# Layer norm, multi-head attention and top-1 expert layer with residual sum

A Trainium2 kernel in raw Bass, and a series of changes to it. Each change is traced through the code, then its result is given.

The kernel normalises 2,048 tokens of width 128, runs 16 attention heads in 8 pairs over 4 query blocks each, adds a top-1 expert layer of 8 experts, and sums both with the input and a bias in `Y`. It is written directly for the engines: each engine runs `first`, then block 0, a loop of 3 turns with 8 blocks each, 7 further blocks and `last`, for `NB = 32` blocks of 16 key steps. In a block the tensor engine forms scores in `SB`, the products for the row maxima in `MB` and the output in `OB`, while the bank `XB` is passed among all the smaller products by `take_spare`. ScalarE takes exponentials and copies, VectorE and Pool each sum the exponentials of one head, and SP moves data. Explicit semaphores order the engines against each other and, outside the tensor engine's own sequence, dependent instructions on one engine as well.

## The inputs

The reference program's inputs, by name, type and shape:

~~~text
L0_attn_x: float32 [1, 2048, 128]
L0_attn_Wq: float32 [128, 1024]
L0_attn_Wk: float32 [128, 1024]
L0_attn_Wv: float32 [128, 1024]
L0_attn_Wo: float32 [1024, 128]
L0_attn_bo: float32 [128]
L0_ffn_router_w: float32 [8, 128]
L0_ffn_expert_fc: float32 [8, 128, 512]
L0_ffn_expert_proj: float32 [8, 128, 512]
~~~

## The kernel

This version passes the check below.

~~~python
from contextlib import ExitStack
import numpy as np
import concourse.bass as bass
from concourse import mybir
F32 = mybir.dt.float32
F32R = mybir.dt.float32r
U32 = mybir.dt.uint32
I32 = mybir.dt.int32
ALU = mybir.AluOpType
ACT = mybir.ActivationFunctionType
AX = mybir.AxisListType
S, D, H, DH = 2048, 128, 16, 64
E, HD = 8, 512
P = 128
NT = S // P
QB = 512
JB = S // QB
TB = QB // P
PAIRS = H // 2
NB = PAIRS * JB
NC = HD // P
SCALE = DH ** -0.5
EPS = 1e-5
class Lin:
    def __init__(self, off, coef=0, i=None):
        self.off, self.coef, self.i = off, (coef if i is not None else 0), i
    def __add__(self, k):
        return Lin(self.off + k, self.coef, self.i)
    def __sub__(self, k):
        return self + (-k)
    def __floordiv__(self, k):
        assert self.coef % k == 0
        return Lin(self.off // k, self.coef // k, self.i)
    def __mod__(self, k):
        assert self.coef % k == 0
        return self.off % k
    def place(self, a, r=0):
        v = a * self.off + r
        return v if self.i is None else self.i * (a * self.coef) + v
    def times(self, a, r=0):
        assert self.i is None or a * self.off + r >= 1
        return self.place(a, r)
def wait(eng, sem, value):
    if isinstance(value, int) and value <= 0:
        return
    eng.wait_ge(sem, value)
def address(eng, value):
    return value if isinstance(value, int) else eng.snap(value)
LEAD = 4
UNITS = 16
RING = 4
AT_DEN, AT_KV, AT_Q, AT_WO, AT_NM, AT_T = 2, (4, 6), 8, 10, 12, 13
AT_TOK, AT_UP, AT_DOWN = 5, 7, 12
LOOP = 8
TURNS = (NB - 1) // LOOP
TILES = LOOP * TURNS
assert TILES >= NT + E - 1
AT_LOGIT, AT_RANK = 2, 5
BACK = (4, 5, 6, 7)
def layer(nc, x, wq, wk, wv, wo, bo, router_wT, fc, projT, out):
    with ExitStack() as ctx:
        def sb(name, shape, dt=F32):
            return ctx.enter_context(nc.sbuf_tensor(name, shape, dt))
        def sem(name):
            return ctx.enter_context(nc.semaphore(name))
        def bank(name, n=1):
            return ctx.enter_context(nc.psum_tensor(name, [P, n * QB], F32))
        Y = sb("Y", [P, NT, D])
        xT, xhi, xlo = sb("xT", [P, S]), sb("xhi", [P, S], F32R), sb("xlo", [P, S], F32R)
        ident, ones = sb("ident", [P, P]), sb("ones", [P, P])
        own = [slice(0, DH), slice(DH, P)]
        other = [slice(DH, P), slice(0, DH)]
        maxrow = [slice(DH, DH + 1), slice(0, 1)]
        K1, K2 = ([[sb(f"{n}_{k}{h}", [P, S], F32R) for h in range(2)] for k in range(2)] for n in ("K1", "K2"))
        Q1, Q2 = ([[sb(f"{n}_{k}{h}", [P, QB], F32R) for h in range(2)] for k in range(JB)] for n in ("Q1", "Q2"))
        V = [sb(f"V{k}", [P, NT, P]) for k in range(2)]
        qhi, qlo, khi, klo = (sb(n, [P, QB], F32R) for n in ("qhi", "qlo", "khi", "klo"))
        wraw = [sb(f"wraw{k}", [P, 3, P]) for k in range(2)]
        whi = [sb(f"whi{k}", [P, 2, P], F32R) for k in range(2)]
        wlo = [sb(f"wlo{k}", [P, 2, P], F32R) for k in range(2)]
        wo_s = [sb(f"wo{k}", [P, D]) for k in range(2)]
        EX = [[sb(f"ex{h}{k}", [P, QB]) for k in range(RING)] for h in range(2)]
        acc = [[sb(f"acc{h}{k}", [P, QB]) for k in range(2)] for h in range(2)]
        xn = V[1]
        mean, var, std, rstd = (sb(n_, [P, NT]) for n_ in ("mean", "var", "std", "rstd"))
        bob, eps = sb("bob", [P, D]), sb("eps", [P, 1])
        rw = sb("rw", [P, E])
        pick, mask, total, cum, place = (sb(n_, [P, E, NT]) for n_ in ("pick", "mask", "total", "cum", "place"))
        top, slot = sb("top", [P, NT]), sb("slot", [P, NT], U32)
        tiles_of, end, start_ = (sb(n_, [P, E]) for n_ in ("tiles_of", "end", "start"))
        past, owner, owner_i = sb("past", [P, TILES, E]), sb("owner", [P, TILES]), sb("owner_i", [P, TILES], I32)
        before_p, gate = sb("before_p", [P, P]), sb("gate", [P, E, NT])
        falling, tokens_in, tile_no, one_e = (
            sb(n_, [P, k]) for n_, k in (("falling", E), ("tokens_in", NT), ("tile_no", TILES), ("one_e", E)))
        tok, tokT, w1, w2 = sb("tok", [P, D]), sb("tokT", [P, P]), sb("w1", [P, HD]), sb("w2", [P, NC, D])
        up, hid, res = sb("up", [P, NC * P]), sb("hid", [P, NC * P]), sb("res", [P, D])
        sorted_x = nc.dram_tensor("sorted_x", (TILES * P, D), F32, kind="Internal").ap()
        sorted_y = nc.dram_tensor("sorted_y", (TILES * P, D), F32, kind="Internal").ap()
        osb, rd, on = sb("osb", [P, QB]), sb("rd", [P, QB]), sb("on", [P, QB])
        mx, nm = sb("mx", [P, 2, UNITS]), sb("nm", [P, 2, UNITS // 2])
        mrow = sb("mrow", [UNITS // 2, P], F32R)
        MB = [bank(f"MB{k}", 2) for k in range(2)]
        SB = [bank(f"SB{h}") for h in range(2)]
        OB, XB = bank("OB"), bank("XB")
        t_s, t_m, t_pv, t_q, t_k, t_v, t_den, t_wo, t_nm = (
            sem(f"t_{n}") for n in ("s", "m", "pv", "q", "k", "v", "den", "wo", "nm"))
        a_e, a_o, a_q, a_k, a_w, a_v, a_nm = (sem(f"a_{n}") for n in ("e", "o", "q", "k", "w", "v", "nm"))
        v_m, v_nm, v_q, v_k, v_w, v_a, v_rd, v_y = (
            sem(f"v_{n}") for n in ("m", "nm", "q", "k", "w", "a", "rd", "y"))
        g_a, g_on, g_c = sem("g_a"), sem("g_on"), sem("g_c")
        d_x, d_c = [sem(f"d_x{j}") for j in range(JB)], sem("d_c")
        v_ln, v_xc, v_xn, a_sq, a_std, t_x, a_x, a_hi, v_lo, g_y, g_i = (
            sem(n_) for n_ in ("v_ln", "v_xc", "v_xn", "a_sq", "a_std", "t_x", "a_x", "a_hi", "v_lo", "g_y", "g_i"))
        d_zero, t_lg, t_rk, v_r, v_mask, v_slot, v_own, d_sort = (
            sem(n_) for n_ in ("d_zero", "t_lg", "t_rk", "v_r", "v_mask", "v_slot", "v_own", "d_sort"))
        d_tile, t_tok, t_up, t_down, a_tok, a_up, a_res, g_hid, d_res, d_back, v_back = (
            sem(n_) for n_ in ("d_tile", "t_tok", "t_up", "t_down", "a_tok", "a_up", "a_res", "g_hid", "d_res", "d_back", "v_back"))
        d_q, d_nm = ([sem(f"d_{n}{k}") for k in range(JB)] for n in ("q", "nm"))
        d_k, d_w, d_wo = ([sem(f"d_{n}{k}") for k in range(2)] for n in ("k", "w", "wo"))
        d_out = sem("d_out")
        QD, KD = 6 * 16, 6 * 16
        def unit(n, kt):
            g = UNITS + kt + LEAD
            return n + g // UNITS, g % UNITS
        def added(n, kt):
            return n.times(NT - 1, max(kt, 1))
        def kv_jobs(n):
            j = n % JB
            return [("k" if j < 2 else "v", n // JB + 1, 2 * (j % 2) + c) for c in range(2)]
        def schedule(eng, first, block, last):
            first()
            block(Lin(0))
            with eng.Fori(0, TURNS) as i:
                for b in range(1, LOOP + 1):
                    block(Lin(b, LOOP, i))
            for n in range(1 + LOOP * TURNS, NB):
                block(Lin(n))
            last()
        def before(n, limit):
            return n.i is not None or n.off < limit
        def q_ready(eng, m):
            wait(eng, d_q[m % JB], (m // JB).times(QD, QD))
        BETWEEN = {1: ("v", 0), 3: ("v", 1), 5: ("v", 2), 7: ("v", 3), 9: ("q", 1), 12: ("q", 2)}
        START = [SB[0], SB[1], OB, XB]
        def k_ready(eng, pair):
            wait(eng, d_k[pair % 2], (pair // 2).times(JB * KD, JB * KD))
        def chunk(a, j):
            return a[:, j * TB:(j + 1) * TB, :]
        def over(a, n):
            return a.unsqueeze(2).to_broadcast([P, a.shape[1], n])
        def under(a, n):
            return a.unsqueeze(1).to_broadcast([P, n, a.shape[1]])
        def has_tile(n):
            return n.i is not None or 0 < n.off <= TILES
        with nc.Block() as block:
            @block.sync
            def _(sp):
                def load_w(pair):
                    k, cols = pair % 2, bass.ds(address(sp, pair.place(P)), P)
                    wait(sp, t_v, pair.times(JB, -JB))
                    for n, w in enumerate((wq, wk, wv)):
                        sp.dma_start(wraw[k][:, n, :], w[:, cols]).then_inc(d_w[k], 16)
                def load_wo(pair):
                    rows = bass.ds(address(sp, pair.place(P)), P)
                    if pair.i is not None or pair.off:
                        wait(sp, t_wo, pair.times(JB, 1 - JB))
                    sp.dma_start(wo_s[pair % 2][:, :], wo[rows, :]).then_inc(d_wo[pair % 2], 16)
                def copy(dst, src, s):
                    sp.dma_start(dst.bitcast(F32), src.bitcast(F32)).then_inc(s, 16)
                def spread_q(m):
                    k = m % JB
                    wait(sp, v_q, m.times(1, 1))
                    for h in range(2):
                        copy(Q1[k][h][own[h], :], qhi[own[h], :], d_q[k])
                        copy(Q2[k][h][own[h], :], qhi[own[h], :], d_q[k])
                        copy(Q1[k][h][other[h], :], qlo[own[h], :], d_q[k])
                def spread_k(pair, c):
                    k, q = pair % 2, slice(c * QB, (c + 1) * QB)
                    wait(sp, v_k, pair.times(JB, c + 1))
                    for h in range(2):
                        copy(K1[k][h][own[h], q], khi[own[h], :], d_k[k])
                        copy(K1[k][h][other[h], q], khi[own[h], :], d_k[k])
                        copy(K2[k][h][own[h], q], klo[own[h], :], d_k[k])
                def place_max(m):
                    k = m % JB
                    wait(sp, a_nm, m.times(1, 1))
                    wait(sp, g_c, 1)
                    for h in range(2):
                        copy(Q2[k][h][maxrow[h], :], mrow[h * TB:(h + 1) * TB, :], d_nm[k])
                def load_tile(r):
                    e = sp.value_load(owner_i[0:1, bass.ds(r.place(1), 1)], min_val=0, max_val=E - 1)
                    sp.dma_start(tok[:, :], sorted_x[bass.ds(r.place(P), P), :]).then_inc(d_tile, 16)
                    sp.dma_start(w1[:, :], fc[bass.ds(e, 1), :, :].rearrange("e d h -> d (e h)")).then_inc(d_tile, 16)
                    sp.dma_start(w2[:, :, :], projT[bass.ds(e, 1), :, :].rearrange("e (c p) d -> p (e c) d", p=P))\
                      .then_inc(d_tile, 16)
                def store_tile(r):
                    wait(sp, a_res, r.times(1, 1))
                    sp.dma_start(sorted_y[bass.ds(r.place(P), P), :], res[:, :]).then_inc(d_res, 16)
                def first():
                    xv = x.rearrange("o (t p) d -> p (o t) d", p=P)
                    for j in range(JB):
                        sp.dma_start(chunk(Y, j), chunk(xv, j)).then_inc(d_x[j], 16)
                    load_w(Lin(0))
                    sp.dma_start(rw[:, :], router_wT).then_inc(d_c, 16)
                    sp.dma_start(bob[:, :], bo.rearrange("(o d) -> o d", o=1).to_broadcast([P, D])).then_inc(d_c, 16)
                    load_w(Lin(1))
                    load_wo(Lin(0))
                    sp.wait_ge(g_i, 1)
                    sp.dma_start(sorted_x.rearrange("(r p) d -> p r d", p=P), under(res[:, :], TILES)).then_inc(d_res, 16)
                    for c in range(JB):
                        spread_k(Lin(0), c)
                    for m in range(3):
                        spread_q(Lin(m))
                    place_max(Lin(0))
                def one(n):
                    pair = n // JB
                    if has_tile(n):
                        sp.wait_ge(d_sort, 16 * NT)
                        sp.wait_ge(v_own, 1)
                        load_tile(n - 1)
                    if before(n, NB - JB):
                        for kind, p, c in kv_jobs(n):
                            if kind == "k":
                                spread_k(p, c)
                    if n % JB == 1:
                        if before(n, NB - 2 * JB):
                            load_w(pair + 2)
                    if before(n, NB - 3):
                        spread_q(n + 3)
                    if n % JB == 1 and before(n, NB - JB):
                        load_wo(pair + 1)
                    if has_tile(n):
                        store_tile(n - 1)
                    if before(n, NB - 1):
                        place_max(n + 1)
                def last():
                    ov = out.rearrange("o (t p) d -> p (o t) d", p=P)
                    for j in range(JB):
                        sp.wait_ge(v_y, NB - JB + j + 1)
                        sp.dma_start(ov[:, j * TB:(j + 1) * TB, :], Y[:, j * TB:(j + 1) * TB, :]).then_inc(d_out, 16)
                    sp.wait_ge(d_out, 16 * JB)
                schedule(sp, first, one, last)
            @block.gpsimd
            def _(pool):
                def add(n, kt):
                    a = acc[1][n % 2]
                    wait(pool, a_e, n.times(2 * NT, 2 * kt + 2))
                    if kt == 1:
                        src = EX[1][0]
                    else:
                        wait(pool, g_a, n.times(NT - 1, kt - 1))
                        src = a
                    pool.tensor_tensor(a[:, :], src[:, :], EX[1][kt % RING][:, :], ALU.add).then_inc(g_a, 1)
                def normalise(n):
                    wait(pool, v_rd, n.times(1, 1))
                    wait(pool, a_o, n.times(1, 1))
                    pool.tensor_tensor(on[:, :], osb[:, :], rd[:, :], ALU.mult).then_inc(g_on, 1)
                def square(r):
                    wait(pool, a_up, r.times(1, 1))
                    pool.tensor_tensor(hid[:, :], up[:, :], up[:, :], ALU.mult).then_inc(g_hid, 1)
                def indexed(k):
                    return bass.IndirectOffsetOnAxis(ap=slot[:, k:k + 1], axis=0)
                def sort_tokens(ks):
                    pool.wait_ge(v_slot, 1)
                    pool.wait_ge(d_res, 16)
                    for k in ks:
                        pool.indirect_dma_start(sorted_x, indexed(k), xn[:, k, :], None).then_inc(d_sort, 16)
                def fetch_results(ks):
                    pool.wait_ge(d_res, 16 * (TILES + 1))
                    pool.wait_ge(t_pv, NT * (NB - JB))
                    for k in ks:
                        pool.indirect_dma_start(V[0][:, k, :], None, sorted_y, indexed(k)).then_inc(d_back, 16)
                def first():
                    pool.memset(res[:, :], 0.0).then_inc(g_i, 1)
                    pool.memset(eps[:, :], EPS).then_inc(g_i, 1)
                    pool.memset(ident[:, :], 0.0).then_inc(g_i, 1)
                    pool.wait_ge(g_i, 3)
                    pool.affine_select(out=ident[:, :], in_=ident[:, :], compare_op=ALU.not_equal, fill=1.0,
                                       base=0, pattern=[[-1, P]], channel_multiplier=1).then_inc(g_i, 1)
                    pool.memset(ones[:, :], 1.0).then_inc(g_i, 1)
                    pool.wait_ge(g_i, 5)
                    pool.affine_select(out=before_p[:, :], in_=ones[:, :], compare_op=ALU.is_gt, fill=0.0,
                                       base=0, pattern=[[1, P]], channel_multiplier=-1)
                    pool.memset(one_e[:, :], 1.0)
                    pool.memset(gate[:, :, 1:NT], 1.0)
                    pool.memset(gate[:, :, 0:1], 0.0)
                    for a, n, step, base in ((falling, E, -1, E), (tokens_in, NT, P, 0), (tile_no, TILES, 1, 0)):
                        ins = pool.iota(a[:, :], [[step, n]], base=base, channel_multiplier=0,
                                        allow_small_or_imprecise_dtypes=True)
                    ins.then_inc(g_i, 1)
                    pool.wait_ge(g_i, 6)
                    ins = []
                    for h in range(2):
                        for k in range(2):
                            pool.memset(K2[k][h][other[h], :].bitcast(F32), 0.0)
                        for k in range(JB):
                            ins.append(pool.memset(Q2[k][h][other[h], :].bitcast(F32), 0.0))
                    ins[-1].then_inc(g_c, 1)
                    pool.wait_ge(g_c, 1)
                    for h in range(2):
                        for k in range(2):
                            ins = pool.memset(K2[k][h][maxrow[h], :].bitcast(F32), 1.0)
                    ins.then_inc(g_c, 1)
                    pool.wait_ge(g_c, 2)
                    pool.wait_ge(d_c, 32)
                    for j in range(JB):
                        pool.wait_ge(v_xc, j + 1)
                        pool.tensor_tensor(chunk(Y, j), chunk(Y, j), under(bob[:, :], TB), ALU.add).then_inc(g_y, 1)
                def one(n):
                    for kt in range(1, NT):
                        add(n, kt)
                        if kt == 5 and not (n.i is None and n.off == 0):
                            normalise(n - 1)
                        if kt == AT_UP + 1 and has_tile(n):
                            square(n - 1)
                        if kt >= 8 and n.i is None and n.off == 0:
                            sort_tokens((2 * kt - NT, 2 * kt - NT + 1))
                        if n.i is None and n.off == NB - JB:
                            fetch_results((kt,) if kt > 1 else (0, 1))
                schedule(pool, first, one, lambda: normalise(Lin(NB - 1)))
            @block.scalar
            def _(act):
                def exps(n, kt):
                    for h in range(2):
                        wait(act, t_s, n.times(2 * NT, 2 * kt + h + 1))
                        old = (n, kt - RING) if kt >= RING else (n - 1, kt - RING + NT)
                        if n.i is not None or n.off > 0 or kt >= RING:
                            wait(act, t_pv, old[0].times(NT, old[1] + 1))
                            wait(act, (v_a, g_a)[h], added(*old))
                        act.activation(EX[h][kt % RING][:, :], SB[h][:, :], ACT.Exp).then_inc(a_e, 1)
                def split_w(pair):
                    k = pair % 2
                    wait(act, d_w[k], (pair // 2).times(48, 48))
                    wait(act, t_q, pair.times(JB, -JB))
                    act.activation(whi[k][:, :, :], wraw[k][:, 0:2, :], ACT.Copy).then_inc(a_w, 1)
                def high_q(m, XB=XB):
                    wait(act, t_q, m.times(1, 1))
                    if before(m, 1) and m.i is None:
                        pass
                    else:
                        q_ready(act, m - 1)
                    act.activation(qhi[:, :], XB[:, :], ACT.Copy, scale=SCALE).then_inc(a_q, 1)
                def kv(kind, pair, c, XB=XB):
                    if kind == "k":
                        wait(act, t_k, pair.times(JB, c + 1))
                        if c:
                            wait(act, d_k[pair % 2], (pair // 2).times(JB * KD, c * KD))
                        elif not (pair.i is None and pair.off == 0):
                            k_ready(act, pair - 1)
                        act.activation(khi[:, :], XB[:, :], ACT.Copy).then_inc(a_k, 1)
                    else:
                        wait(act, t_v, pair.times(JB, c + 1))
                        wait(act, t_pv, pair.times(NT * JB, 1 - NT * JB))
                        act.activation(V[pair % 2][:, c * TB:(c + 1) * TB, :].rearrange("p t d -> p (t d)"), XB[:, :],
                                       ACT.Copy).then_inc(a_v, 1)
                def max_rows(m):
                    wait(act, t_nm, m.times(1, 1))
                    if not (m.i is None and m.off == 0):
                        old = m - 1
                        wait(act, d_nm[old % JB], (old // JB).times(32, 32))
                    act.activation(mrow[:, :], XB[0:UNITS // 2, 0:P], ACT.Copy).then_inc(a_nm, 1)
                def take_o(n):
                    wait(act, t_pv, n.times(NT, NT))
                    act.activation(osb[:, :], OB[:, :], ACT.Copy).then_inc(a_o, 1)
                def root(j):
                    act.wait_ge(v_xc, j + 1)
                    act.wait_ge(g_i, 2)
                    for k in range(j * TB, (j + 1) * TB):
                        ins = act.activation(EX[1][j][:, k % TB * D:(k % TB + 1) * D], xn[:, k, :], ACT.Square, accum_out=var[:, k:k + 1])
                    ins.then_inc(a_sq, 1)
                    act.wait_ge(a_sq, j + 1)
                    c = slice(j * TB, (j + 1) * TB)
                    act.activation(std[:, c], var[:, c], ACT.Sqrt, bias=eps[:, 0:1], scale=1.0 / D).then_inc(a_std, 1)
                def turned(j):
                    q = slice(j * QB, (j + 1) * QB)
                    act.wait_ge(t_x, j + 1)
                    act.activation(xhi[:, q], MB[j % 2][:, 0:QB], ACT.Copy).then_inc(a_hi, 1)
                    act.activation(xT[:, q], MB[j % 2][:, 0:QB], ACT.Copy).then_inc(a_x, 1)
                def copy_tokens(r):
                    wait(act, t_tok, r.times(1, 1))
                    act.activation(tokT[:, :], XB[:, 0:P], ACT.Copy).then_inc(a_tok, 1)
                def rectify(r):
                    wait(act, t_up, r.times(1, 1))
                    act.activation(up[:, :], XB[:, :], ACT.Relu).then_inc(a_up, 1)
                def take_result(r):
                    wait(act, t_down, r.times(1, 1))
                    wait(act, d_res, r.times(16, 16))
                    act.activation(res[:, :], XB[:, 0:D], ACT.Copy).then_inc(a_res, 1)
                def first():
                    split_w(Lin(0))
                    for j in range(JB + 2):
                        if j < JB:
                            root(j)
                        if 1 <= j <= JB:
                            turned(j - 1)
                        if j >= 2:
                            kv("k", Lin(0), j - 2, START[j - 2])
                    high_q(Lin(0), SB[0])
                    for u in range(UNITS):
                        if u in BETWEEN:
                            kind, c = BETWEEN[u]
                            if kind == "v":
                                kv("v", Lin(0), c)
                            else:
                                high_q(Lin(c))
                    max_rows(Lin(0))
                def one(n):
                    for kt in range(NT):
                        exps(n, kt)
                        if has_tile(n):
                            if kt == AT_TOK:
                                copy_tokens(n - 1)
                            if kt == AT_UP:
                                rectify(n - 1)
                            if kt == AT_DOWN:
                                take_result(n - 1)
                        if kt == 0 and not (n.i is None and n.off == 0):
                            take_o(n - 1)
                        if kt == 1 and n % JB == 0 and before(n, NB - JB):
                            split_w(n // JB + 1)
                        if kt in AT_KV and before(n, NB - JB):
                            kv(*kv_jobs(n)[AT_KV.index(kt)])
                        if kt == AT_Q and before(n, NB - 3):
                            high_q(n + 3)
                        if kt == AT_T and before(n, NB - 1):
                            max_rows(n + 1)
                schedule(act, first, one, lambda: take_o(Lin(NB - 1)))
            @block.vector
            def _(dve):
                def maxima(m, u):
                    wait(dve, t_m, m.times(UNITS, u + 1))
                    dve.tensor_reduce(mx[:, m % 2, u:u + 1], MB[u % 2][:, :], AX.X, ALU.max).then_inc(v_m, 1)
                def minus_max(m):
                    wait(dve, v_m, m.times(UNITS, UNITS))
                    wait(dve, t_nm, m.times(1, -1))
                    dve.tensor_reduce(nm[:, m % 2, :], mx[:, m % 2, :].rearrange("p (a b) -> p a b", b=2), AX.X,
                                      ALU.max, negate=True).then_inc(v_nm, 1)
                def add(n, kt):
                    a = acc[0][n % 2]
                    wait(dve, a_e, n.times(2 * NT, 2 * kt + 1))
                    if kt == 1:
                        src = EX[0][0]
                    else:
                        wait(dve, v_a, n.times(NT - 1, kt - 1))
                        src = a
                    dve.tensor_tensor(a[:, :], src[:, :], EX[0][kt % RING][:, :], ALU.add).then_inc(v_a, 1)
                def low_w(pair):
                    k = pair % 2
                    wait(dve, a_w, pair.times(1, 1))
                    dve.tensor_tensor(wlo[k][:, :, :], wraw[k][:, 0:2, :], whi[k][:, :, :], ALU.subtract).then_inc(v_w, 1)
                def centre(j):
                    c = slice(j * TB, (j + 1) * TB)
                    dve.wait_ge(d_x[j], 16)
                    dve.tensor_reduce(mean[:, c], chunk(Y, j), AX.X, ALU.add).then_inc(v_ln, 1)
                    dve.wait_ge(v_ln, 2 * j + 1)
                    dve.tensor_scalar(mean[:, c], mean[:, c], 1.0 / D, None, ALU.mult).then_inc(v_ln, 1)
                    dve.wait_ge(v_ln, 2 * j + 2)
                    dve.tensor_tensor(chunk(xn, j), chunk(Y, j), over(mean[:, c], D), ALU.subtract).then_inc(v_xc, 1)
                def scale(j):
                    c = slice(j * TB, (j + 1) * TB)
                    dve.wait_ge(a_std, j + 1)
                    dve.reciprocal(rstd[:, c], std[:, c]).then_inc(v_xn, 1)
                    dve.wait_ge(v_xn, 2 * j + 1)
                    dve.tensor_tensor(chunk(xn, j), chunk(xn, j), over(rstd[:, c], D), ALU.mult).then_inc(v_xn, 1)
                def low_x(j):
                    q = slice(j * QB, (j + 1) * QB)
                    dve.wait_ge(a_hi, j + 1)
                    dve.wait_ge(a_x, j + 1)
                    dve.tensor_tensor(xlo[:, q], xT[:, q], xhi[:, q], ALU.subtract).then_inc(v_lo, 1)
                routed = [0]
                def step(ins):
                    routed[0] += 1
                    ins.then_inc(v_r, 1)
                    dve.wait_ge(v_r, routed[0])
                def choose():
                    logit = XB[:, 0:NT * E].rearrange("p (t e) -> p e t", e=E)
                    by_tile = logit.rearrange("p e t -> p t e")
                    dve.wait_ge(t_lg, 1)
                    dve.wait_ge(g_i, 6)
                    step(dve.tensor_reduce(top[:, :], by_tile, AX.X, ALU.max))
                    step(dve.tensor_tensor(pick[:, :, :], logit, under(top[:, :], E), ALU.is_equal))
                    step(dve.tensor_tensor(pick[:, :, :], pick[:, :, :], over(falling[:, :], NT), ALU.mult))
                    step(dve.tensor_reduce(top[:, :], pick[:, :, :].rearrange("p e t -> p t e"), AX.X, ALU.max))
                    dve.tensor_tensor(mask[:, :, :], pick[:, :, :], under(top[:, :], E), ALU.is_equal).then_inc(v_mask, 1)
                def rank():
                    earlier = XB[:, 0:NT * E].rearrange("p (e t) -> p e t", e=E)
                    dve.wait_ge(t_rk, 1)
                    step(dve.tensor_copy(total[:, :, :].rearrange("p e t -> p (e t)"), XB[:, NT * E:2 * NT * E]))
                    dve.tensor_copy(place[:, :, :], earlier).then_inc(v_mask, 1)
                    step(dve.tensor_tensor_scan(cum[:, :, :].rearrange("p e t -> p (e t)"), gate[:, :, :].rearrange("p e t -> p (e t)"),
                                                total[:, :, :].rearrange("p e t -> p (e t)"), 0.0, ALU.mult, ALU.add))
                    dve.wait_ge(v_mask, 2)
                    step(dve.tensor_tensor(place[:, :, :], place[:, :, :], cum[:, :, :], ALU.add))
                    step(dve.tensor_tensor(place[:, :, :], place[:, :, :], total[:, :, :], ALU.subtract))
                    step(dve.tensor_tensor(total[:, :, :], cum[:, :, NT - 1:NT].to_broadcast([P, E, NT]),
                                           under(tokens_in[:, :], E), ALU.is_gt))
                    step(dve.tensor_reduce(tiles_of[:, :], total[:, :, :], AX.X, ALU.add))
                    step(dve.tensor_tensor_scan(end[:, :], one_e[:, :], tiles_of[:, :], 0.0, ALU.mult, ALU.add))
                    step(dve.tensor_tensor(start_[:, :], end[:, :], tiles_of[:, :], ALU.subtract))
                    step(dve.scalar_tensor_tensor(out=place[:, :, :], in0=over(start_[:, :], NT), scalar=float(P),
                                                  in1=place[:, :, :], op0=ALU.mult, op1=ALU.add))
                    step(dve.tensor_tensor(place[:, :, :], place[:, :, :], mask[:, :, :], ALU.mult))
                    step(dve.tensor_reduce(top[:, :], place[:, :, :].rearrange("p e t -> p t e"), AX.X, ALU.add))
                    dve.tensor_copy(slot[:, :], top[:, :]).then_inc(v_slot, 1)
                    step(dve.tensor_tensor(past[:, :, :], over(tile_no[:, :], E), under(end[:, :], TILES), ALU.is_ge))
                    step(dve.tensor_reduce(owner[:, :], past[:, :, :], AX.X, ALU.add))
                    dve.tensor_scalar(owner_i[:, :], owner[:, :], float(E - 1), None, ALU.min).then_inc(v_own, 1)
                def take_back(j):
                    dve.wait_ge(d_back, 16 * NT)
                    dve.wait_ge(v_y, NB - JB)
                    dve.tensor_tensor(chunk(Y, j), chunk(Y, j), chunk(V[0], j), ALU.add).then_inc(v_back, 1)
                def low_q(m, XB=XB):
                    wait(dve, a_q, m.times(1, 1))
                    dve.scalar_tensor_tensor(out=qlo[:, :], in0=XB[:, :], scalar=SCALE, in1=qhi[:, :],
                                             op0=ALU.mult, op1=ALU.subtract).then_inc(v_q, 1)
                def low_k(pair, c, XB=XB):
                    wait(dve, a_k, pair.times(JB, c + 1))
                    dve.tensor_tensor(klo[:, :], XB[:, :], khi[:, :], ALU.subtract).then_inc(v_k, 1)
                def invert(n):
                    wait(dve, t_den, n.times(1, 1))
                    dve.reciprocal(rd[:, :], XB[:, :]).then_inc(v_rd, 1)
                def sum_up(n):
                    wait(dve, t_wo, n.times(1, 1))
                    if n.i is None and n.off == NB - JB:
                        dve.wait_ge(v_back, JB)
                    y = Y[:, (n % JB) * TB:(n % JB + 1) * TB, :].rearrange("p t d -> p (t d)")
                    dve.tensor_tensor(y, XB[:, :], y, ALU.add).then_inc(v_y, 1)
                def first():
                    for j in range(JB + 3):
                        if j < JB:
                            centre(j)
                        if 1 <= j <= JB:
                            scale(j - 1)
                        if j == 1:
                            low_w(Lin(0))
                        if 2 <= j <= JB + 1:
                            low_x(j - 2)
                        if j >= 3:
                            low_k(Lin(0), j - 3, START[j - 3])
                    low_q(Lin(0), SB[0])
                    for u in range(UNITS):
                        maxima(Lin(0), u)
                        if u in BETWEEN and BETWEEN[u][0] == "q":
                            low_q(Lin(BETWEEN[u][1]))
                    minus_max(Lin(0))
                    for u in range(LEAD):
                        maxima(Lin(1), u)
                def one(n):
                    start = n.i is None and n.off == 0
                    for kt in range(NT):
                        m, u = unit(n, kt)
                        if before(m, NB):
                            maxima(m, u)
                        if kt > 1:
                            add(n, kt - 1)
                        if kt == 0 and not start:
                            add(n - 1, NT - 1)
                        if kt == 1 and n % JB == 0 and before(n, NB - JB):
                            low_w(n // JB + 1)
                        if kt == AT_DEN and not start:
                            invert(n - 1)
                        if kt in AT_KV and before(n, NB - JB):
                            kind, pair, c = kv_jobs(n)[AT_KV.index(kt)]
                            if kind == "k":
                                low_k(pair, c)
                        if start and kt == AT_LOGIT:
                            choose()
                        if start and kt == AT_RANK:
                            rank()
                        if n.i is None and n.off == NB - JB + 1 and kt in BACK:
                            take_back(BACK.index(kt))
                        if kt == AT_Q and before(n, NB - 3):
                            low_q(n + 3)
                        if kt == AT_WO:
                            if start:
                                dve.wait_ge(g_y, JB)
                            else:
                                sum_up(n - 1)
                        if kt == AT_NM and before(n, NB - 1):
                            minus_max(n + 1)
                def last():
                    add(Lin(NB - 1), NT - 1)
                    invert(Lin(NB - 1))
                    sum_up(Lin(NB - 1))
                schedule(dve, first, one, last)
            @block.tensor
            def _(pe):
                freed = [None]
                def take_spare(sem_, value):
                    if freed[0]:
                        wait(pe, *freed[0])
                    freed[0] = (sem_, value)
                def turn_x(j):
                    pe.wait_ge(v_xn, 2 * j + 2)
                    if j >= 2:
                        pe.wait_ge(a_x, j - 1)
                    for k in range(TB):
                        mm = pe.transpose(MB[j % 2][:, k * P:(k + 1) * P], xn[:, j * TB + k, :], ident[:, :])
                    mm.then_inc(t_x, 1)
                def logits():
                    take_spare(v_mask, 1)
                    pe.wait_ge(d_c, 32)
                    for k in range(NT):
                        mm = pe.matmul(XB[:, k * E:(k + 1) * E], xT[:, k * P:(k + 1) * P], rw[:, :], start=True, stop=True)
                    mm.then_inc(t_lg, 1)
                def ranks():
                    take_spare(v_mask, 2)
                    pe.wait_ge(g_i, 6)
                    pe.wait_ge(v_mask, 1)
                    chosen = mask[:, :, :].rearrange("p e t -> p (e t)")
                    pe.matmul(XB[:, 0:NT * E], before_p[:, :], chosen, start=True, stop=True)
                    pe.matmul(XB[:, NT * E:2 * NT * E], ones[:, :], chosen, start=True, stop=True).then_inc(t_rk, 1)
                def turn_tokens(r):
                    take_spare(a_tok, r.times(1, 1))
                    wait(pe, d_tile, r.times(48, 48))
                    pe.transpose(XB[:, 0:P], tok[:, :], ident[:, :]).then_inc(t_tok, 1)
                def expert_up(r):
                    take_spare(a_up, r.times(1, 1))
                    wait(pe, a_tok, r.times(1, 1))
                    for c in range(NC):
                        mm = pe.matmul(XB[:, c * P:(c + 1) * P], w1[:, c * P:(c + 1) * P], tokT[:, :], start=True, stop=True)
                    mm.then_inc(t_up, 1)
                def expert_down(r):
                    take_spare(a_res, r.times(1, 1))
                    wait(pe, g_hid, r.times(1, 1))
                    for c in range(NC):
                        mm = pe.matmul(XB[:, 0:D], hid[:, c * P:(c + 1) * P], w2[:, c, :], start=(c == 0), stop=(c == NC - 1))
                    mm.then_inc(t_down, 1)
                def scores(n, kt):
                    par, k, keys = (n // JB) % 2, n % JB, slice(kt * P, (kt + 1) * P)
                    for h in range(2):
                        wait(pe, a_e, n.times(2 * NT, 2 * kt + h - 1))
                        if kt == 0:
                            q_ready(pe, n)
                        pe.matmul(SB[h][:, :], K1[par][h][:, keys], Q1[k][h][:, :], start=True, stop=False)
                        if kt == 0 and h == 0:
                            wait(pe, d_nm[k], (n // JB).times(32, 32))
                            wait(pe, g_c, 2)
                        pe.matmul(SB[h][:, :], K2[par][h][:, keys], Q2[k][h][:, :], start=False, stop=True).then_inc(t_s, 1)
                def max_unit(m, u):
                    h, q, half = u // 8, u % 8 // 2, u % 2
                    par, k = (m // JB) % 2, m % JB
                    wait(pe, v_m, m.times(UNITS, u - 1))
                    if u == 0:
                        q_ready(pe, m)
                        k_ready(pe, m // JB)
                    for c in range(2):
                        keys = slice((2 * half + c) * QB, (2 * half + c + 1) * QB)
                        mm = pe.matmul(MB[u % 2][:, c * QB:(c + 1) * QB], Q1[k][h][:, q * P:(q + 1) * P],
                                       K1[par][h][:, keys], start=True, stop=True)
                    mm.then_inc(t_m, 1)
                def times_v(n, kt):
                    wait(pe, a_e, n.times(2 * NT, 2 * kt + 2))
                    if kt == 0:
                        wait(pe, a_o, n.times(1))
                        wait(pe, a_v, (n // JB).times(JB, JB))
                    for h in range(2):
                        mm = pe.matmul(OB[own[h], :], V[(n // JB) % 2][:, kt, own[h]], EX[h][kt % RING][:, :],
                                       start=(kt == 0), stop=(kt == NT - 1))
                    mm.then_inc(t_pv, 1)
                def split_product(w, par, c, XB):
                    q = slice(c * QB, (c + 1) * QB)
                    pe.matmul(XB[:, :], whi[par][:, w, :], xhi[:, q], start=True, stop=False)
                    pe.matmul(XB[:, :], wlo[par][:, w, :], xhi[:, q], start=False, stop=False)
                    return pe.matmul(XB[:, :], whi[par][:, w, :], xlo[:, q], start=False, stop=True)
                def make_q(m, bank=XB):
                    if bank is XB:
                        take_spare(v_q, m.times(1, 1))
                    wait(pe, v_w, (m // JB).times(1, 1))
                    split_product(0, (m // JB) % 2, m % JB, bank).then_inc(t_q, 1)
                def make_kv(kind, pair, c, bank=XB):
                    if kind == "k":
                        if bank is XB:
                            take_spare(v_k, pair.times(JB, c + 1))
                        wait(pe, v_w, pair.times(1, 1))
                        split_product(1, pair % 2, c, bank).then_inc(t_k, 1)
                    else:
                        take_spare(a_v, pair.times(JB, c + 1))
                        wait(pe, d_w[pair % 2], (pair // 2).times(48, 48))
                        for k in range(TB):
                            tok = slice((c * TB + k) * P, (c * TB + k + 1) * P)
                            mm = pe.matmul(XB[:, k * P:(k + 1) * P], xT[:, tok], wraw[pair % 2][:, 2, :],
                                           start=True, stop=True)
                        mm.then_inc(t_v, 1)
                def denominators(n):
                    take_spare(v_rd, n.times(1, 1))
                    wait(pe, v_a, n.times(NT - 1, NT - 1))
                    wait(pe, g_a, n.times(NT - 1, NT - 1))
                    for h in range(2):
                        mm = pe.matmul(XB[own[h], :], ones[:, 0:DH], acc[h][n % 2][:, :], start=True, stop=True)
                    mm.then_inc(t_den, 1)
                def project(n):
                    take_spare(v_y, n.times(1, 1))
                    pair = n // JB
                    wait(pe, g_on, n.times(1, 1))
                    wait(pe, d_wo[pair % 2], (pair // 2).times(16, 16))
                    for q in range(TB):
                        mm = pe.matmul(XB[:, q * P:(q + 1) * P], on[:, q * P:(q + 1) * P], wo_s[pair % 2][:, :],
                                       start=True, stop=True)
                    mm.then_inc(t_wo, 1)
                def turn_max(m):
                    take_spare(a_nm, m.times(1, 1))
                    wait(pe, v_nm, m.times(1, 1))
                    pe.transpose(XB[0:UNITS // 2, 0:P], nm[:, m % 2, :], ident[:, :]).then_inc(t_nm, 1)
                def first():
                    pe.wait_ge(g_i, 4)
                    for j in range(JB + 1):
                        if j < JB:
                            turn_x(j)
                        if j:
                            pe.wait_ge(v_lo, j)
                            make_kv("k", Lin(0), j - 1, START[j - 1])
                    pe.wait_ge(v_k, 1)
                    make_q(Lin(0), SB[0])
                    for u in range(UNITS):
                        max_unit(Lin(0), u)
                        if u in BETWEEN:
                            kind, c = BETWEEN[u]
                            if kind == "v":
                                make_kv("v", Lin(0), c)
                            else:
                                make_q(Lin(c))
                    turn_max(Lin(0))
                    for u in range(LEAD):
                        max_unit(Lin(1), u)
                def one(n):
                    start = n.i is None and n.off == 0
                    if n.i is not None and n.off == 1:
                        freed[0] = (a_nm, n.times(1, 1))
                    for kt in range(NT):
                        scores(n, kt)
                        m, u = unit(n, kt)
                        if before(m, NB):
                            max_unit(m, u)
                        if kt == AT_DEN and not start:
                            denominators(n - 1)
                        if start and kt == AT_LOGIT:
                            logits()
                        if start and kt == AT_RANK:
                            ranks()
                        if has_tile(n):
                            if kt == AT_TOK:
                                turn_tokens(n - 1)
                            if kt == AT_UP:
                                expert_up(n - 1)
                            if kt == AT_DOWN:
                                expert_down(n - 1)
                        if kt in AT_KV and before(n, NB - JB):
                            make_kv(*kv_jobs(n)[AT_KV.index(kt)])
                        if kt == AT_Q and before(n, NB - 3):
                            make_q(n + 3)
                        if kt == AT_WO and not start:
                            project(n - 1)
                        if kt == AT_T and before(n, NB - 1):
                            turn_max(n + 1)
                        if kt % 2 == 0:
                            for d in (2, 1):
                                if kt:
                                    times_v(n, kt - d)
                                elif not start:
                                    times_v(n - 1, NT - d)
                    if n.i is not None and n.off == LOOP:
                        freed[0] = (a_nm, LOOP * TURNS + 2)
                def last():
                    times_v(Lin(NB - 1), NT - 2)
                    times_v(Lin(NB - 1), NT - 1)
                    denominators(Lin(NB - 1))
                    project(Lin(NB - 1))
                schedule(pe, first, one, last)
def kernel(L0_attn_x, L0_attn_Wq, L0_attn_Wk, L0_attn_Wv, L0_attn_Wo, L0_attn_bo, L0_ffn_router_w, L0_ffn_expert_fc,
           L0_ffn_expert_proj):
    import concourse.bacc as bacc
    from concourse.bass_utils import run_bass_kernel_spmd
    nc = bacc.Bacc("TRN2", target_bir_lowering=False, num_devices=1)
    ins = {
        "x": L0_attn_x, "wq": L0_attn_Wq, "wk": L0_attn_Wk, "wv": L0_attn_Wv, "wo": L0_attn_Wo, "bo": L0_attn_bo,
        "router_wT": np.asarray(L0_ffn_router_w).T, "fc": L0_ffn_expert_fc,
        "projT": np.asarray(L0_ffn_expert_proj).transpose(0, 2, 1),
    }
    ins = {n: np.ascontiguousarray(a) for n, a in ins.items()}
    aps = [nc.dram_tensor(n, a.shape, mybir.dt.from_np(a.dtype), kind="ExternalInput").ap() for n, a in ins.items()]
    out = nc.dram_tensor("out", (1, S, D), F32, kind="ExternalOutput").ap()
    layer(nc, *aps, out)
    r = run_bass_kernel_spmd(nc, [ins], core_ids=[0])
    return r.results[0]["out"]
~~~

## The check

Each version is built for the chip and then run in the instruction-level simulator with its race detector on. The run must end, and the outputs must be finite and agree with the reference within bounds. A version can fail by a data race (a PSUM bank conflict among them), a semaphore race, a deadlock, NaN or inf, wrong values, a read of memory that it has not written, or a refusal by the build. The simulator fills memory that was never written with NaN and refuses most reads of bytes that still belong to an earlier tile.

## Change 1, to the kernel above

~~~diff
--- before.py
+++ after.py
@@ -366,7 +366,7 @@
                     act.wait_ge(v_xc, j + 1)
                     act.wait_ge(g_i, 2)
                     for k in range(j * TB, (j + 1) * TB):
-                        ins = act.activation(EX[1][j][:, k % TB * D:(k % TB + 1) * D], xn[:, k, :], ACT.Square, accum_out=var[:, k:k + 1])
+                        ins = act.activation(EX[1][j][:, 0:D], xn[:, k, :], ACT.Square, accum_out=var[:, k:k + 1])
                     ins.then_inc(a_sq, 1)
                     act.wait_ge(a_sq, j + 1)
                     c = slice(j * TB, (j + 1) * TB)
~~~

In `root`, the change sends all four `ACT.Square` outputs of a chunk to the same columns, `EX[1][j][:, 0:D]`, instead of a separate slice for each `k`. Two things are to be checked: whether successive unwaited writes to `EX[1][j][:, 0:D]` on one engine are ordered and their values never read, and whether `a_sq` still covers all four `accum_out` columns of `var` before the `Sqrt` reads them.

`root(0)` issues four Squares on ScalarE, for `k` from 0 to 3, each 128 columns wide. In the kernel they fill columns 0:128, 128:256, 256:384 and 384:512 of `EX[1][0]`. Here all four name columns 0:128. The waits on `v_xc` and `g_i` stand before the loop, and only the fourth Square increments `a_sq`. The Trainium skill's page "ScalarE: Activation LUTs" states that back-to-back ACTIVATEs overlap by about 93 ns, so one can start before the one in front of it has completed. The Square for `k = 1` writes the bytes that the Square for `k = 0` writes, and no wait stands between them.

The columns `var[:, k:k + 1]` stay distinct, `ins` is still the fourth Square, and `act.wait_ge(a_sq, j + 1)` still precedes the `Sqrt`, so that place is untouched.

Nobody reads the Square values: `exps` rewrites all of `EX[1][j]` before `add` or `times_v` reads it. A chip's output would not change, but the check's race detector refuses two unordered writes to `EX[1][0]`.

Verdict: it fails with a data race.

Result: the version failed with a data race.

~~~text
RaceCondition: Single-core race (core 0)
WRITE(ex10) without proper synchronization with prior op WRITE(ex10) which is Activation instruction #2, but this WRITE is only synchronized with Activation instructions through #0.
Prior Instruction I-2130 : ACT Activation wait:S[g_i]>=2 out=[dt.float32@ex10_set:[[512, 128], [1, 128]], dt.float32@var_set:[[16, 128], [1, 1]]] in=[dt.float32@V1_set:[[2048, 128], [1, 128]], 0, 1, 0] func=ActivationFunctionType.Square 
Current Instruction I-2131 : ACT Activation out=[dt.float32@ex10_set:[[512, 128], [1, 128]], dt.float32@var_set+1:[[16, 128], [1, 1]]] in=[dt.float32@V1_set+128:[[2048, 128], [1, 128]], 0, 1, 0] func=ActivationFunctionType.Square 
~~~

## Change 2, to the kernel above

~~~diff
--- before.py
+++ after.py
@@ -301,7 +301,6 @@
                         for k in range(2):
                             ins = pool.memset(K2[k][h][maxrow[h], :].bitcast(F32), 1.0)
                     ins.then_inc(g_c, 1)
-                    pool.wait_ge(g_c, 2)
                     pool.wait_ge(d_c, 32)
                     for j in range(JB):
                         pool.wait_ge(v_xc, j + 1)
~~~

The change removes `pool.wait_ge(g_c, 2)`, so Pool no longer waits for its `K2` `maxrow` memsets of 1.0 before going on to the `Y` additions. Two things are to be checked: whether the wait on `g_c` in `scores` orders all four `maxrow` memsets before the tensor engine reads `K2`, and whether Pool's later instructions touch no bytes that those memsets write.

Four one-partition memsets of 2,048 elements write the rows: two on partition 64 (`maxrow[0]`), then two on partition 0 (`maxrow[1]`). The last one carries the second `g_c` increment. Each Q7 core takes instructions in order, and an instruction completes only when all eight cores are done, so `g_c` at 2 covers all four. `wait(pe, g_c, 2)` precedes the first `K2` matmul in `scores`, and this place holds.

The additions read `Y` and `bob` and write `Y`, so they touch no byte of `K2`. The cores do meet, however. The Trainium skill's page "GPSIMD Engine Reference" states that consecutive Pool instructions are no barrier between Q7 cores. Cores count from an instruction's first partition: the memset of `K2[1][0][maxrow[0], :]` writes partition 64 with core 0, while the 128-partition addition to `chunk(Y, 0)` writes partitions 64 to 79 with core 4.

The remaining waits, `d_c` at 32 and `v_xc` at 1, speak for DMAs and VectorE. The last Pool completion awaited is `g_c` at 1, before these memsets. Two cores can therefore write one partition group at once, which is a race that can corrupt data on a chip.

Verdict: it fails with a data race.

Result: the version failed with a data race.

~~~text
RaceCondition: Serialization hazard (Pool instruction with Q7 core 0 writing SBUF partitions 64-79 then Pool instruction with Q7 core 4 writing SBUF partitions 64-79): the earlier instruction is Pool instruction #31 and engine Pool is only synchronized with Pool instructions through #29 when the current instruction issues; two Q7 cores both reading, or both writing, the same 16 SBUF partitions at the same time can corrupt data and hang the Pool engine (seen on trn2 hardware). Make the Pool engine wait for the earlier instruction's completion before it issues the current one.
Earlier instruction:
I-708 :  PL Memset out=[dt.float32@K2_10_set+131072:[[2048, 1], [1, 2048]]] mode=Const constant=1065353216 
Current instruction:
[cut]
~~~

## Change 3, to the kernel above

~~~diff
--- before.py
+++ after.py
@@ -288,7 +288,6 @@
                         ins = pool.iota(a[:, :], [[step, n]], base=base, channel_multiplier=0,
                                         allow_small_or_imprecise_dtypes=True)
                     ins.then_inc(g_i, 1)
-                    pool.wait_ge(g_i, 6)
                     ins = []
                     for h in range(2):
                         for k in range(2):
~~~

The change removes `pool.wait_ge(g_i, 6)`, so Pool goes from the last `iota` to the `K2` and `Q2` memsets without waiting. Two things are to be checked: whether the waits on `g_i` in `choose` and `ranks` cover every constant written before that `iota`, `before_p` and `gate` included, and whether the `K2` and `Q2` memsets depend on nothing the removed wait ordered.

After `pool.wait_ge(g_i, 5)` Pool issues seven instructions: the `affine_select` into `before_p`, one memset of `one_e`, two of `gate`, and three iotas, the last of which carries the sixth `g_i` increment. Each Q7 core works in order and completion needs all eight, so `g_i` at 6 covers all seven. `choose` waits for 6 before `falling`, and so before `gate` in `rank` on the same engine; `ranks` waits for 6 before `before_p`. This place holds.

The memsets read nothing and write only `K2` and `Q2`, so no byte is shared with the constants. The first of them is `K2[0][0][other[0], :]`, on partitions 64 to 127. Cores count from an instruction's first partition, so core 0 writes partitions 64 to 79 there, while core 4 writes that group for the 128-partition iota into `tile_no`.

The Trainium skill's page "GPSIMD Engine Reference" states that a core can start its next instruction while others still write the previous one. No Pool completion after the fifth `g_i` increment is awaited before this memset. Core 0 can write the group while core 4 writes it, a race that can corrupt data on a chip.

Verdict: it fails with a data race.

Result: the version failed with a data race.

~~~text
RaceCondition: Serialization hazard (Pool instruction with Q7 core 4 writing SBUF partitions 64-79 then Pool instruction with Q7 core 0 writing SBUF partitions 64-79): the earlier instruction is Pool instruction #17 and engine Pool is only synchronized with Pool instructions through #10 when the current instruction issues; two Q7 cores both reading, or both writing, the same 16 SBUF partitions at the same time can corrupt data and hang the Pool engine (seen on trn2 hardware). Make the Pool engine wait for the earlier instruction's completion before it issues the current one.
Earlier instruction:
I-692 :  PL Iota out=[dt.float32@tile_no_set:[[24, 128], [1, 24]]] pattern=[[1, 24]] base=0 channel_multiplier=0  update:S[g_i]++1
Current instruction:
I-693 :  PL Memset out=[dt.float32@K2_00_set+131072:[[2048, 64], [1, 2048]]] mode=Const constant=0 
~~~

## Change 4, to the kernel above

~~~diff
--- before.py
+++ after.py
@@ -301,7 +301,6 @@
                         for k in range(2):
                             ins = pool.memset(K2[k][h][maxrow[h], :].bitcast(F32), 1.0)
                     ins.then_inc(g_c, 1)
-                    pool.wait_ge(g_c, 2)
                     pool.wait_ge(d_c, 32)
                     for j in range(JB):
                         pool.wait_ge(v_xc, j + 1)
@@ -366,7 +365,7 @@
                     act.wait_ge(v_xc, j + 1)
                     act.wait_ge(g_i, 2)
                     for k in range(j * TB, (j + 1) * TB):
-                        ins = act.activation(EX[1][j][:, k % TB * D:(k % TB + 1) * D], xn[:, k, :], ACT.Square, accum_out=var[:, k:k + 1])
+                        ins = act.activation(EX[1][j][:, 0:D], xn[:, k, :], ACT.Square, accum_out=var[:, k:k + 1])
                     ins.then_inc(a_sq, 1)
                     act.wait_ge(a_sq, j + 1)
                     c = slice(j * TB, (j + 1) * TB)
~~~

The change removes `pool.wait_ge(g_c, 2)` after the `K2` `maxrow` memsets and sends all four `ACT.Square` outputs of a chunk to `EX[1][j][:, 0:D]`. Two things are to be checked: whether repeated unwaited writes to `EX[1][j][:, 0:D]` on one engine are ordered and never read, and whether the wait on `g_c` in `scores` orders every `maxrow` memset before `K2` is read.

In `root(0)` the four Squares for `k` 0 to 3 all write columns 0:128 of `EX[1][0]`. Their waits stand before the loop, only the fourth increments `a_sq`, and back-to-back ACTIVATEs overlap on ScalarE. The Square for `k = 1` therefore writes the same bytes with no wait on the Square for `k = 0`. `exps` overwrites the values unread, so a chip's output would not change, but the writes are unordered and the race detector refuses them.

The last of four `maxrow` memsets carries the second `g_c` increment, and completion needs all eight Q7 cores, so `wait(pe, g_c, 2)` in `scores` covers them. A second fault lies on Pool: core 0 writes partition 64 for `maxrow[0]`, while core 4 can write partitions 64 to 79 of `Y`.

Both faults need `v_xc` at 1. Pool's addition also stands behind `pool.wait_ge(g_c, 1)`: twelve memsets of 4 × 2,048 + 8 × 512 = 12,288 elements along the free dimension, over 10 µs at 1.2 GHz. The Squares need 1.2 MiB of loads, about 3.5 µs of transfer plus about 2 µs of fixed DMA cost, one short copy in `split_w`, and three short VectorE instructions. The write to `EX[1][0]` is met first.

Verdict: it fails with a data race.

Result: the version failed with a data race.

~~~text
RaceCondition: Single-core race (core 0)
WRITE(ex10) without proper synchronization with prior op WRITE(ex10) which is Activation instruction #2, but this WRITE is only synchronized with Activation instructions through #0.
Prior Instruction I-2129 : ACT Activation wait:S[g_i]>=2 out=[dt.float32@ex10_set:[[512, 128], [1, 128]], dt.float32@var_set:[[16, 128], [1, 1]]] in=[dt.float32@V1_set:[[2048, 128], [1, 128]], 0, 1, 0] func=ActivationFunctionType.Square 
Current Instruction I-2130 : ACT Activation out=[dt.float32@ex10_set:[[512, 128], [1, 128]], dt.float32@var_set+1:[[16, 128], [1, 1]]] in=[dt.float32@V1_set+128:[[2048, 128], [1, 128]], 0, 1, 0] func=ActivationFunctionType.Square 
~~~
